# A change to a kernel

A Trainium2 kernel in raw Bass. Each change is traced through the code before it is run; then its result is given, and at the end why.

## The inputs

From the reference program:

~~~python
kernel_name = 'mk_perceiver_d1_seqx_r4_f44c73'
~~~

The reference program's inputs, by name, type and shape:

~~~text
x: float32 [16, 64, 512]
ctx_512: float32 [16, 1601, 128]
L0_xattn_Wq: float32 [512, 512]
L0_xattn_Wkv_expand: float32 [1024, 128]
L0_xattn_Wout: float32 [512, 512]
L0_attn_q_a_w: float32 [192, 512]
L0_attn_q_a_ln_w: float32 [192]
L0_attn_q_b_w: float32 [5120, 192]
L0_attn_kv_a_w: float32 [192, 512]
L0_attn_kv_a_ln_w: float32 [128]
L0_attn_kv_b_w: float32 [5120, 128]
L0_attn_o_w: float32 [512, 1280]
L0_ffn_gate_w: float32 [64, 512]
L0_ffn_gate_up_proj: float32 [64, 512, 384]
L0_ffn_down_proj: float32 [64, 192, 512]
L0_ffn_shared_gate_w: float32 [384, 512]
L0_ffn_shared_up_w: float32 [384, 512]
L0_ffn_shared_down_w: float32 [512, 384]
~~~

## The kernel

This version passes the check below. Parts that the changes do not touch are left out, as marked.

~~~python
from contextlib import ExitStack
import numpy as np
import concourse.bass as bass
from concourse import mybir
B, SQ, D = 16, 64, 512
TOK = B * SQ
P = 128
NT = TOK // P
KD = D // P
XH, XD, XL = 16, 32, 128
MH, DN, DR, DV = 20, 192, 64, 64
QR, KL = 192, 128
E, TOPK, CAP, FI = 64, 6, 128, 192
SI = 2 * FI
H3 = FI // 3
R = 4
# ... lines 17 to 19 left out
C_ID, C_MASK, C_BEFORE, C_IOTA, C_ONES = 0, 128, 256, 384, 512
C_COS, C_SIN, C_TOK = 640, 704, 768
C_SPARE, C_EPS5, C_EPS6, C_HEAD, C_COLS = 776, 777, 778, 779, 784
# ... lines 23 to 50 left out
        for lag, kind in ((1, "R"), (2, "T"), (3, "A")):
# ... lines 52 to 54 left out
def job(t, *names):
    return [("job", n, t) for n in names]
def keys(t, *groups):
    return [("K", ("A", g), t) for g in groups]
def second_and_next(t, cross=True, start=True):
    b = [(("B", k), t) for k in range(MH // 4)]
    a = [(("A", k), t + 1) for k in range(XH // 4)]
    if cross:
        units = [a[0], a[1], b[0], b[1], a[2], b[2], a[3], b[3], b[4]]
        between = {0: job(t, "r0", "l0"), 1: job(t, "l1", "v2_0") + keys(t + 1, 2), 2: job(t, "r1"), 3: job(t, "l2") + keys(t + 1, 3),
                   4: job(t, "r2"), 5: job(t, "l3"), 6: job(t, "l4"), 7: job(t, "v2_1"), 8: job(t, "v2_2")}
        if start:
# ... lines 67 to 76 stand in the diff
    o += attend(units, between)
    del o[o.index(("R",) + b[4]) + 1:]
    if start:
        o += job(t + 2, "xT", "v")
    o += [("T",) + b[3], ("A",) + (a[3] if cross else b[2])]
    o += [("T",) + b[4]] if cross else job(t, "d2") + [("T",) + b[4]]
    if cross:
        o += job(t + 1, "o")
    o += [("A",) + b[3], ("A",) + b[4]]
# ... lines 86 to 105 stand in the diff
    o += attend([(("A", k), 0) for k in range(XH // 4)],
                {1: keys(0, 2), 2: [("ctx", "ctx", 1)] + keys(0, 3) + job(0, "M0"), 3: job(0, "M1"), 4: job(0, "M2"), 5: job(0, "M3")})
    o += job(0, "M4", "M5", "M6", "M7")
    o += job(1, "xT", "v") + job(0, "o") + [("stat", "ln2", 0), ("norm", "ln2", 0)] + job(0, "x2T", "M8")
    return o + job(1, "k") + keys(1, 0, 1) + job(0, "a") + job(1, "q") + job(0, "M9")
O2_BEGIN = 6
# ... lines 112 to 118 stand in the diff
NJOBS, NUNITS = len(NTH["job"]), len(NTH["S"])
assert PER_LOOP["job"] % 2 == 0 and PER_LOOP["S"] % 6 == 0
def nth(kind, name, i, t):
    if type(i) is int:
# ... lines 123 to 126 left out
def build(nc, x, ctxT, consts, wqT, wkvT, woutT, waT, lnq, lnkv, wqb, wqrT, wkb, wvbT, woT,
          gateT, gate_up, down, sgT, suT, sdT, out):
    fp32, u32 = mybir.dt.float32, mybir.dt.uint32
    ALU, ACT, AX = mybir.AluOpType, mybir.ActivationFunctionType, mybir.AxisListType
    hold = ExitStack()
    with hold:
        x3n_rows = nc.dram_tensor("x3n_rows", [ROWS, D], fp32).ap()
# ... lines 134 to 136 left out
        cst = sb("cst", [P, C_COLS])
        x_all = sb("x_all", [P, NT, D])
        x3nT = sb("x3nT", [P, KD, TOK])
        small = sb("small", [P, 64])
        ARENA = 43700
        arena = sb("arena", [P, ARENA])
        used = [0]
        def take(*shape):
            n = int(np.prod(shape))
            v = arena[:, used[0]:used[0] + n]
            used[0] += n
            assert used[0] <= ARENA, used
            if len(shape) == 2:
                v = v.rearrange("p (a b) -> p a b", b=shape[1])
            elif len(shape) == 3:
                v = v.rearrange("p (a b c) -> p a b c", b=shape[1], c=shape[2])
            return v
# ... lines 154 to 159 left out
        dead_at_last_tile = used[0]
# ... lines 161 to 166 left out
        hid_first = take(SI // P, 512)
# ... lines 168 to 171 left out
        used[0] = mark
        WoT, v2, qr, c2T, ql = take(MH // 2, D), take(MH * DV), take(MH // 2, P), take(MH // 2, P), take(MH, P)
        qc0, qc1, klT = take(P), take(P), take(P)
        assert used[0] <= end_attention
        used[0] = 0
        WgT, WsgT, WsuT = take(KD, E), take(KD, SI), take(KD, SI)
        assert used[0] <= dead_at_last_two
# ... lines 179 to 198 stand in the diff
        scratch = take(NT * TOPK, E)
        used[0] = mark + NT * TOPK * P
        odd_sums = arena[:, used[0]:used[0] + NT * D].rearrange("p (a b) -> p a b", b=D)
        pair = take(NT * TOPK, 2, E)
# ... lines 203 to 210 left out
        mx8, sum8, rsum8 = small[:, 32:40], small[:, 40:48], small[:, 48:56]
        ident, mask = cst[:, C_ID:C_ID + P], cst[:, C_MASK:C_MASK + P]
# ... lines 213 to 215 left out
        job_bank, s_bank, t_bank, a_bank = (bank_pair(n) for n in ("job_bank", "s_bank", "t_bank", "a_bank"))
        PER = {}
        def sem(name, per=0):
            s = hold.enter_context(nc.semaphore(name))
            PER[name] = per
            return s, name
# ... lines 222 to 231 left out
        loaded = {n: sem(f"loaded_{n}") for n in (
# ... lines 233 to 235 left out
        copied = [sem(f"copied{k}") for k in range(2)]
# ... lines 237 to 244 left out
        av_ready, av_copied = sem("av_ready"), sem("av_copied")
        dve_chain = sem("dve_chain")
        rows_stored = sem("rows_stored")
        rows_gone = sem("rows_gone")
        zeros_stored = sem("zeros_stored")
        def bank_of(i, name, t):
            return job_bank[nth("job", name, i, t) % 2]
        def jobs(i, n):
            return n // 2 + 1 if type(i) is int else i * (PER_LOOP["job"] // 2) + (n // 2 + 1)
        def wait_filled(eng, i, name, t):
            n = nth("job", name, i, t)
            eng.wait_ge(filled[n % 2][0], jobs(i, n))
        def wait_copied(eng, i, *names, free_for=None):
            latest = {}
            if free_for is not None:
                n = nth("job", free_for[0], i, free_for[1]) - 2
                latest[n % 2] = n
            for name, t in names:
                n = nth("job", name, i, t)
                latest[n % 2] = max(n, latest.get(n % 2, n))
            for slot, n in sorted(latest.items()):
                if n >= 0:
                    eng.wait_ge(copied[slot][0], jobs(i, n))
        JOBS_IN = [(NJOBS + 1) // 2, NJOBS // 2]
# ... lines 269 to 272 left out
        def all_steps(eng, do):
            for kind, name, t in FIRST:
                do(0, kind, name, t)
            with eng.Fori(0, REPEATS) as i:
                for kind, name, t in LOOP:
# ... lines 278 to 293 stand in the diff
        gx_loaded = [sem(f"gx_loaded{r}", 16) for r in range(R)]
        gx_turned, gxT_copied = sem("gx_turned", R), sem("gxT_copied", R)
        gu_filled, silu_done, hid_ready = sem("gu_filled", R), sem("silu_done", R), sem("hid_ready", R)
        rows_copied = sem("rows_copied")
        eo_filled, eo_ready = sem("eo_filled", R), sem("eo_ready", R)
        added = [sem(f"added{k}", 8 * R) for k in range(2)]
        even_loaded = [sem(f"even_loaded{h}") for h in range(2)]
        odd_loaded = [sem(f"odd_loaded{t}") for t in range(NT)]
        out_ready = sem("out_ready")
        out_stored = sem("out_stored")
        block = hold.enter_context(nc.Block())
        @block.sync
        def _(sp):
            sp.sem_inc(rows_gone[0], 1)
            xt = x.rearrange("(t p) d -> p t d", p=P)
            sp.dma_start(cst[:], consts).then_inc(loaded["consts"][0], 16)
            sp.dma_start(x_all[:, 0], xt[:, 0]).then_inc(loaded["x0"][0], 16)
            sp.dma_start(ctxT_all[:, 0:2 * P], ctxT[:, 0:2 * P]).then_inc(loaded["ctx0"][0], 16)
            sp.dma_start(WkvT, wkvT).then_inc(loaded["wkv"][0], 16)
            sp.dma_start(WqT, wqT.rearrange("(k p) n -> p k n", p=P)).then_inc(loaded["wq"][0], 16)
            sp.dma_start(x_all[:, 1], xt[:, 1]).then_inc(loaded["x1"][0], 16)
            for c in range(2):
                h = slice(c * MH // 2, (c + 1) * MH // 2)
                for dst, src in ((wqb0[:, h], wqb[0:P, h]), (wkb0[:, h], wkb[0:P, h]),
                                 (wqb1[0:DN - P, h], wqb[P:DN, h]), (wkb1[0:DN - P, h], wkb[P:DN, h])):
                    sp.dma_start(dst, src).then_inc(loaded[f"qkb{c}"][0], 16)
            for name, dst, src in (
# ... lines 321 to 324 left out
                    ("x2", x_all[:, 2:NT], xt[:, 2:NT]), ("ctx2", ctxT_all[:, 2 * P:], ctxT[:, 2 * P:])):
                sp.dma_start(dst, src).then_inc(loaded[name][0], 16)
            wait_filled(sp, 0, "M9", 0)
            sp.dma_start(WoT, woT.rearrange("(k p) n -> p k n", p=P)).then_inc(loaded["wo"][0], 16)
# ... lines 329 to 334 stand in the diff
                    rows = x3n_rows[tokens(i, t), :]
                    sp.dma_start(rows, xn3).then_inc(rows_stored[0], 16)
                    sp.wait_ge(rows_stored[0], 16 * (t + 1) if type(i) is int else i * 32 + 16 * (t + 1))
                    sp.sem_inc(rows_gone[0], 1)
                if type(i) is int and (kind, t) == ("job", NT - 2):
                    if name == "aT":
                        wait_filled(sp, 0, "q", NT - 1)
                        wait_filled(sp, 0, "k", NT - 1)
                        sp.dma_start(WsgT, sgT.rearrange("(k p) n -> p k n", p=P)).then_inc(loaded["sg"][0], 16)
                        sp.dma_start(WsuT, suT.rearrange("(k p) n -> p k n", p=P)).then_inc(loaded["su"][0], 16)
                        sp.dma_start(WgT, gateT.rearrange("(k p) n -> p k n", p=P)).then_inc(loaded["gate"][0], 16)
# ... lines 346 to 368 stand in the diff
                for r in range(R):
                    sp.wait_ge(eo_filled[0], i * R + (r + 1 - R))
                    load_expert(i, r)
            sp.wait_ge(added[0][0], 16 * E // 2)
            for h in range(2):
                half = slice(h * NT // 2, (h + 1) * NT // 2)
                sp.dma_start(x_all[:, half], sums[0][h * TOK // 2:(h + 1) * TOK // 2].rearrange("(t p) d -> p t d", p=P)
                             ).then_inc(even_loaded[h][0], 16)
            sp.wait_ge(added[1][0], 16 * E // 2)
            for t in range(NT):
                sp.dma_start(odd_sums[:, t], sums[1][t * P:(t + 1) * P]).then_inc(odd_loaded[t][0], 16)
            for t in range(NT):
                sp.wait_ge(out_ready[0], t + 1)
                sp.dma_start(out[t * P:(t + 1) * P], x_all[:, t]).then_inc(out_stored[0], 16)
            sp.wait_ge(out_stored[0], 16 * NT)
        @block.gpsimd
        def _(pool):
# ... lines 386 to 389 left out
            pool.wait_ge(loaded["consts"][0], 16)
            pool.wait_ge(loaded["ctx0"][0], 16)
            def step(i, kind, name, t):
                if kind == "ctx":
                    if t + (type(i) is not int) > 0:
                        wait_filled(pool, i, "k", t - 1)
                        if type(i) is not int:
                            pool.wait_ge(loaded["ctx2"][0], 16)
                            stand()
                    nc.gpsimd.tensor_copy(ctx_cur, ctxT_all[:, tokens(i, t)]).then_inc(ctx_ready[0], 1)
                elif kind == "K":
# ... lines 401 to 407 left out
                    nc.gpsimd.tensor_tensor(
                        kz[:, hg % 2], kT[:, hg].unsqueeze(1).to_broadcast([P, 4, P]),
                        cst[:, C_HEAD:C_HEAD + 4].unsqueeze(2).to_broadcast([P, 4, P]), ALU.mult).then_inc(kz_ready[0], 1)
                elif kind == "R":
                    n = nth("S", name, i, t)
                    wait_unit(pool, rden_ready, name, i, t)
# ... lines 414 to 429 stand in the diff
                stand()
            def gather(i, r, n):
                pool.wait_ge(gx_turned[0], i * R + (r + 1 - R))
                rows_in_place(gather_rows[:, r:r + 1], i * R + r, n)
# ... lines 434 to 436 left out
            def add(i, r, n):
                pool.wait_ge(eo_ready[0], at(eo_ready, i, r + 1))
                rows_in_place(add_rows[:, r:r + 1], i * R + r, n)
                nc.gpsimd.indirect_dma_start(
                    sums[r % 2], bass.IndirectOffsetOnAxis(add_rows[:, r:r + 1], 0), eo[:, r], None,
                    compute_op=ALU.add).then_inc(added[r % 2][0], 16)
            pool.wait_ge(rows_known[0], 1)
# ... lines 444 to 462 left out
        def _(act):
            act.wait_ge(loaded["consts"][0], 16)
            def step(i, kind, name, t):
                def to(dst, src=None):
                    wait_filled(act, i, name, t)
                    n = nth("job", name, i, t)
                    return nc.scalar.copy(dst, job_bank[n % 2][:, :] if src is None else src).then_inc(copied[n % 2][0], 1)
# ... lines 470 to 483 left out
                elif kind == "A":
# ... lines 485 to 490 left out
                    last.then_inc(av_copied[0], 1)
                elif kind == "job":
                    if name[0] == "M":
                        n, m = nth("job", name, i, t), int(name[1])
                        bank = job_bank[n % 2][:, :].rearrange("p (a b c) -> p a b c", a=2, c=P)
                        wait_filled(act, i, name, t)
                        nc.scalar.copy(M0[:, 2 * m:2 * m + 2], bank[:, 0])
                        nc.scalar.copy(M1[0:QR - P, 2 * m:2 * m + 2], bank[0:QR - P, 1]).then_inc(copied[n % 2][0], 1)
# ... lines 499 to 502 left out
                    elif name == "a":
                        bank = bank_of(i, name, t)
                        wait_filled(act, i, name, t)
                        nc.scalar.activation(junk[:, 0:QR], bank[:, 0:QR], ACT.Square, accum_out=ss[:, 0:1])
                        nc.scalar.activation(junk[:, QR:QR + KL], bank[:, QR:QR + KL], ACT.Square, accum_out=ss[:, 1:2]).then_inc(rms_sum[0], 1)
# ... lines 508 to 517 stand in the diff
                    elif name[0] == "r":
                        m = int(name[1])
                        w = min(4, MH // 2 - 4 * m)
                        to(flat(qr[:, 4 * m:4 * m + w]), bank_of(i, name, t)[:, 0:w * P])
                    elif name[0] == "l" and int(name[1]) % 2 == 0:
                        m = int(name[1])
# ... lines 524 to 543 stand in the diff
                if type(i) is not int or i * R + r >= 2:
                    act.wait_ge(gu_filled[0], i * R + (r - 1))
                nc.scalar.copy(gxT[:, r % 2], t_bank[r % 2][:, :]).then_inc(gxT_copied[0], 1)
            def experts(i):
                for r in range(R):
# ... lines 549 to 553 left out
                    nc.scalar.activation(silu_e[0:H3, r % 2], s_bank[r % 2][0:H3, 0:3 * P], ACT.Silu).then_inc(silu_done[0], 1)
            act.wait_ge(table_turned[0], 1)
# ... lines 556 to 561 left out
        def _(dve):
            for n in ("consts", "x0"):
                dve.wait_ge(loaded[n][0], 16)
# ... lines 565 to 570 left out
            def step(i, kind, name, t):
                in_loop = type(i) is not int
                def chained(ins):
                    links[0] += 1
                    ins.then_inc(dve_chain[0], 1)
                    dve.wait_ge(dve_chain[0], i * LINKS_PER_LOOP + links[0] if in_loop else links[0])
# ... lines 577 to 580 left out
                def to(dst, src=None):
                    wait_filled(dve, i, name, t)
                    n = nth("job", name, i, t)
                    nc.vector.tensor_copy(dst, job_bank[n % 2][:, :] if src is None else src).then_inc(copied[n % 2][0], 1)
# ... lines 585 to 593 left out
                elif kind == "norm":
# ... lines 595 to 598 left out
                    dst = {"ln1": xn1, "ln2": xn2, "ln3": xn3}[name]
                    nc.vector.tensor_scalar(dst, residual(i, t), mv[name][:, 0:1], rstd[name],
                                            ALU.subtract, ALU.mult).then_inc(ln_done[name][0], 1)
                elif kind == "S":
# ... lines 603 to 610 left out
                    nc.vector.tensor_scalar(nmx[:, n % 3], mx[:, n % 3], -scale_of[name[0]], None, ALU.mult).then_inc(masked_ready[0], 1)
                elif kind == "R":
                    n = nth("S", name, i, t)
                    wait_unit(dve, exp_done, name, i, t)
                    nc.vector.reciprocal(rden[:, n % 3], den[:, n % 3]).then_inc(rden_ready[0], 1)
                elif kind == "T":
# ... lines 617 to 619 left out
                    nc.vector.tensor_copy(flat(probsT[:, n % 2]), t_bank[n % 2][:, :]).then_inc(pT_copied[0], 1)
                elif kind == "job":
                    bank, slot = bank_of(i, name, t), nth("job", name, i, t) % 2
# ... lines 623 to 627 left out
                        to(flat(xnT))
                    elif name == "q":
                        to(flat(qT))
                    elif name[0] == "l" and int(name[1]) % 2 == 1:
# ... lines 632 to 641 stand in the diff
                        nc.vector.tensor_tensor(x_all[:, m], x_all[:, m], bank[:, :], ALU.add).then_inc(copied[slot][0], 1)
                    elif name in ("o", "o2"):
                        wait_filled(dve, i, name, t)
                        nc.vector.tensor_tensor(residual(i, t), residual(i, t), bank[:, :], ALU.add).then_inc(copied[slot][0], 1)
                    elif name == "a":
# ... lines 647 to 657 left out
                        nc.vector.tensor_scalar(an[:, QR:QR + KL], bank[:, QR:QR + KL], rrms[:, 1:2], None, ALU.mult).then_inc(copied[slot][0], 1)
                    elif name == "aT":
                        wait_filled(dve, i, name, t)
                        nc.vector.tensor_scalar(qc0, bank[:, 0:P], lnq0, None, ALU.mult)
                        nc.vector.tensor_scalar(qc1[0:QR - P], bank[0:QR - P, P:2 * P], lnq1[0:QR - P], None, ALU.mult)
# ... lines 663 to 668 stand in the diff
                step(0, kind, name, t)
            assert links[0] == FIRST_LINKS
            for n in ("lnq0", "lnq1", "lnkv", "x2"):
                dve.wait_ge(loaded[n][0], 16)
            dve.wait_ge(zeros_ready[0], 2)
            with dve.Fori(0, REPEATS) as i:
                for kind, name, t in LOOP:
                    step(i, kind, name, t)
# ... lines 677 to 743 stand in the diff
                g = silu_e[0:H3, r % 2].rearrange("p (m t) -> p m t", t=P)
                u = s_bank[r % 2][H3:2 * H3, 0:3 * P].rearrange("p (m t) -> p m t", t=P)
                nc.vector.tensor_tensor(hid_e[0:H3, r % 2].rearrange("p (m t) -> p m t", t=P), g[:, 0:3:2], u[:, 0:3:2], ALU.mult)
                nc.vector.tensor_tensor(hid_e[H3:2 * H3, r % 2, 0:P], g[:, 1], u[:, 1], ALU.mult).then_inc(hid_ready[0], 1)
            def output(i, r):
# ... lines 749 to 753 left out
                nc.vector.tensor_scalar(eo[:, r], job_bank[r % 2][:, :], w, None, ALU.mult).then_inc(eo_ready[0], 1)
# ... lines 755 to 763 left out
            for t in range(NT):
                dve.wait_ge(even_loaded[t // (NT // 2)][0], 16)
                dve.wait_ge(odd_loaded[t][0], 16)
                nc.vector.tensor_tensor(x_all[:, t], x_all[:, t], odd_sums[:, t], ALU.add).then_inc(out_ready[0], 1)
        @block.tensor
        def _(pe):
            mm = nc.tensor.matmul
            met = set()
            def loads(*names):
                for n in names:
                    if n not in met:
                        met.add(n)
                        pe.wait_ge(loaded[n][0], 16 * (4 if n[:3] == "qkb" else 1))
            def job(i, name, t):
                n = nth("job", name, i, t)
                bank, slot = job_bank[n % 2], n % 2
                def ready(*names):
                    wait_copied(pe, i, *((m, t) for m in names), free_for=(name, t))
# ... lines 782 to 812 left out
                elif name == "o":
                    loads("wout")
                    ready()
                    wait_unit(pe, av_copied, ("A", XH // 4 - 1), i, t)
# ... lines 817 to 838 left out
                elif name[0] == "l":
                    ready("aT")
                    for j in range(4):
                        h, o = 4 * int(name[1]) + j, bank[:, j * P:(j + 1) * P]
                        mm(o, M0[:, h], qc0, start=True, stop=False)
                        last = mm(o, M1[0:QR - P, h], qc1[0:QR - P], start=False, stop=True)
                elif name == "o2":
# ... lines 846 to 865 stand in the diff
                    job(i, name, t)
                elif kind == "begin":
                    pe.wait_ge(loaded["wo"][0], 16)
                    wait_copied(pe, i, free_for=("o2", t))
                    wait_unit(pe, av_copied, ("B", MH // 4 - 2), i, t)
                    for k in range(O2_BEGIN):
                        mm(bank_of(i, "o2", t)[:, :], c2T[:, k], WoT[:, k], start=k == 0, stop=False)
                elif kind == "S":
# ... lines 874 to 881 left out
                    else:
                        if hg == 0:
                            wait_copied(pe, i, ("q", t))
                        pe.wait_ge(kz_ready[0], t * 4 + hg + 1 if type(i) is int else i * 8 + (t * 4 + hg + 1))
# ... lines 886 to 894 left out
                elif kind == "A":
                    n, (which, hg) = nth("S", name, i, t), name
                    wait_unit(pe, pT_copied, name, i, t)
                    wait_unit(pe, av_copied, name, i, t, behind=2)
# ... lines 899 to 902 left out
                    for j in range(4):
                        h = 4 * hg + j
                        if which == "B":
                            o = a_bank[n % 2][DV * (j % 2):DV * (j % 2) + DV, j // 2 * P:j // 2 * P + P]
                            last = mm(o, v2[:, h * DV:(h + 1) * DV], probsT[:, n % 2, j], start=True, stop=True)
                        else:
# ... lines 909 to 914 stand in the diff
            for n in ("wvb", "qr0", "qr1"):
                pe.wait_ge(loaded[n][0], 16)
            with pe.Fori(0, REPEATS) as i:
                for kind, name, t in LOOP:
# ... lines 919 to 960 stand in the diff
                if type(i) is not int or i * R + r >= 2:
                    pe.wait_ge(gxT_copied[0], i * R + (r - 1))
                for k in range(KD):
                    last = nc.tensor.transpose(t_bank[r % 2][:, k * P:(k + 1) * P], gx[:, r, k * P:(k + 1) * P], ident)
                last.then_inc(gx_turned[0], 1)
            def gate_and_up(i, r):
                pe.wait_ge(w_loaded[r][0], at(w_loaded[r], i, 64))
# ... lines 968 to 976 left out
            def down_product(i, r):
# ... lines 978 to 983 left out
                mm(job_bank[r % 2][:, :], hid_e[0:H3, r % 2, P:2 * P], wd1[0:H3, r], start=False, stop=True).then_inc(eo_filled[0], 1)
            def experts(i):
                for r in range(R):
                    if type(i) is not int or i * R + r + 1 < E:
                        turn(i, r + 1)
# ... lines 989 to 994 stand in the diff
            with pe.Fori(1, E // R - 1) as i:
                experts(i)
            experts(E // R - 1)
# ... lines 998 to 1026 left out
~~~

## The check

Each version is built for the chip and then run in the instruction-level simulator with its race detector on. The run must end, and the outputs must be finite and agree with the reference within bounds. A version can fail by a data race, a semaphore race, a deadlock, NaN or inf, wrong values, a read of memory that it has not written, or a refusal by the build. The simulator fills memory that was never written with NaN and refuses most reads of bytes that still belong to an earlier tile.

## Change 1, to the kernel above

~~~diff
--- before.py
+++ after.py
@@ -67,10 +67,10 @@
             between[4] = between[4] + [("stat", "ln1", t + 2)]
             between[5] = [("norm", "ln1", t + 2)] + between[5]
         else:
-            between[5] = between[5] + job(t, "g0", "g1", "g2")
+            between[5] = between[5] + job(t, "g00", "g01", "g02")
     else:
         units = b
-        between = {0: job(t, "l1", "v2_0"), 1: job(t, "r1", "l2"), 2: job(t, "r2", "l3", "v2_1"), 3: job(t, "l4", "d1"), 4: job(t, "v2_2")}
+        between = {0: job(t, "l1", "v2_0", "gl0"), 1: job(t, "r1", "l2"), 2: job(t, "r2", "l3", "v2_1", "gt0") + [("exps", 0, t)], 3: job(t, "l4", "d1"), 4: job(t, "v2_2")}
     o = job(t, "aT") + (job(t, "d0", "r0", "l0") if not cross else [])
     if start:
         o.append(("ctx", "ctx", t + 2))
@@ -86,20 +86,26 @@
     if cross:
         o += [("stat", "ln2", t + 1), ("norm", "ln2", t + 1)]
         if not start:
-            o += job(t, "u0")
+            o += job(t, "u00")
+    else:
+        o.append(("top", 0, t))
     o.append(("begin", "o2", t))
     if cross:
         o += job(t + 1, "x2T")
     o += job(t, "o2") + [("stat", "ln3", t)]
-    o += job(t + 2, "k") + keys(t + 2, 0, 1) if start else job(t, "u1" if cross else "d3")
+    o += job(t + 2, "k") + keys(t + 2, 0, 1) if start else job(t, "u01" if cross else "d3")
     if cross:
         o += job(t + 1, "a")
     o.append(("norm", "ln3", t))
     if start:
         o += job(t + 2, "q")
     elif cross:
-        o += job(t, "u2")
+        o += job(t, "u02")
     return o + job(t, "x3T")
+def last_steps(t):
+    o = job(t, "gl1", "g10", "gt1") + [("exps", 1, t)] + job(t, "g11", "g12") + [("top", 1, t)] + job(t, "u10", "u11")
+    o += [("rank", None, t)] + job(t, "u12", "d4") + [("slots", k, t) for k in range(NT)] + [("turn", None, t)]
+    return o + job(t, "d5", "d6", "d7")
 def first_steps():
     o = [("stat", "ln1", 0), ("norm", "ln1", 0), ("ctx", "ctx", 0)] + job(0, "v", "k") + keys(0, 0, 1) + job(0, "xT", "q")
     o += [("stat", "ln1", 1), ("norm", "ln1", 1)]
@@ -112,7 +118,7 @@
 REPEATS = 3
 FIRST = first_steps()
 LOOP = second_and_next(0) + second_and_next(1)
-LAST = second_and_next(6, start=False) + second_and_next(7, cross=False, start=False)
+LAST = second_and_next(6, start=False) + second_and_next(7, cross=False, start=False) + last_steps(7)
 ALL = FIRST + [(k, n, t + 2 * i) for i in range(REPEATS) for k, n, t in LOOP] + LAST
 NTH = {kind: {(n, t): c for c, (n, t) in enumerate((n, t) for k, n, t in ALL if k == kind)} for kind in ("job", "S")}
 PER_LOOP = {kind: sum(k == kind for k, _, _ in LOOP) for kind in ("job", "S")}
@@ -179,20 +185,20 @@
         used[0] = dead_at_last_two
         WsdT = take(SI // P, D)
         assert used[0] <= dead_at_last_two + KD * D
-        hid_second, silu_s = take(SI // P, 512), take(2, 512)
+        lgT, lg, ex = take(TOK), take(NT, E), take(NT, E)
+        top_w, top_i, top_f = take(NT, 8), take(NT, 8).bitcast(u32), take(NT, 8)
+        choice, chosen_by = take(NT * TOPK, E), take(NT, E)
+        hid_second = take(SI // P, 512)
         assert used[0] <= dead_at_last_tile
+        used[0] = dead_at_last_tile
         wgu, wd0, wd1 = take(R, KD, 2 * FI), take(R, D), take(R, D)
-        choice_at = used[0]
         gx, gxT, eo = take(R, D), take(2, D), take(R, D)
-        choice = arena[:, choice_at:choice_at + NT * TOPK * E].rearrange("p (a b) -> p a b", b=E)
         silu_e, hid_e = take(2, 3 * P), take(2, 2 * P)
         idx_w = take(2, E)
         spare = take(E)
         gather_rows, add_rows = take(R).bitcast(u32), take(R).bitcast(u32)
         row_of = take(E).bitcast(u32)
-        lgT, lg, ex = take(TOK), take(NT, E), take(NT, E)
-        top_w, top_i, top_f = take(NT, 8), take(NT, 8).bitcast(u32), take(NT, 8)
-        chosen_by, before, rank_of = take(NT, E), take(NT, E), take(NT * TOPK)
+        before, rank_of = take(NT, E), take(NT * TOPK)
         mark = used[0]
         hot = take(NT * TOPK, P)
         used[0] = mark
@@ -278,16 +284,11 @@
                     do(i, kind, name, t)
             for kind, name, t in LAST:
                 do(0, kind, name, t)
-        gate_filled, gate_copied = sem("gate_filled"), sem("gate_copied")
-        logits_ready = sem("logits_ready")
-        lg_shifted, lg_exp = sem("lg_shifted"), sem("lg_exp")
-        up_filled, up_silu, up_done = sem("up_filled"), sem("up_silu"), sem("up_done")
-        down_filled, down_added = sem("down_filled"), sem("down_added")
+        lg_exp, choice_ready = sem("lg_exp"), sem("choice_ready")
         before_ready, pos_filled = sem("before_ready"), sem("pos_filled")
-        choice_ready, pair_ready, hot_ready = sem("choice_ready"), sem("pair_ready"), sem("hot_ready")
+        pair_ready, hot_ready = sem("pair_ready"), sem("hot_ready")
         table_filled, table_copied, table_turned = sem("table_filled"), sem("table_copied"), sem("table_turned")
         rows_known = sem("rows_known")
-        route_chain = sem("route_chain")
         pool_chain = sem("pool_chain")
         sums_stored = sem("sums_stored")
         w_loaded = [sem(f"w_loaded{r}", 64) for r in range(R)]
@@ -329,6 +330,13 @@
             sp.wait_ge(zeros_ready[0], 2)
             for rows in (x3n_rows[TOK:ROWS], sums[0][TOK:ROWS], *(sums[1][k * P:(k + 1) * P] for k in range(ROWS // P))):
                 sp.dma_start(rows, zeros).then_inc(zeros_stored[0], 16)
+            def load_expert(i, r):
+                e = i * R + r
+                sp.dma_start(wgu[:, r], gate_up[bass.ds(e, 1)].rearrange("o (k p) n -> p (o k) n", p=P)).then_inc(w_loaded[r][0], 16)
+                rows = down[bass.ds(e, 1)].rearrange("o (f m) n -> m (o f) n", m=3)
+                for m in range(3):
+                    dst = wd1[0:H3, r] if m == 2 else wd0[m * H3:(m + 1) * H3, r]
+                    sp.dma_start(dst, rows[m]).then_inc(w_loaded[r][0], 16)
             def step(i, kind, name, t):
                 if (kind, name) == ("norm", "ln3"):
                     sp.wait_ge(ln_done["ln3"][0], tiles(i, t))
@@ -346,23 +354,13 @@
                     elif name == "o2":
                         wait_filled(sp, 0, "o", NT - 1)
                         sp.dma_start(WsdT, sdT.rearrange("(k p) n -> p k n", p=P)).then_inc(loaded["sd"][0], 16)
+                if (kind, name) == ("job", "x3T") and type(i) is int and t == NT - 1:
+                    wait_copied(sp, 0, ("o2", t), ("x3T", t))
+                    for r in range(R):
+                        load_expert(0, r)
             all_steps(sp, step)
-            for k in range(2):
-                sp.wait_ge(copied[k][0], JOBS_IN[k])
-            def load_expert(i, r):
-                e = i * R + r
-                sp.dma_start(wgu[:, r], gate_up[bass.ds(e, 1)].rearrange("o (k p) n -> p (o k) n", p=P)).then_inc(w_loaded[r][0], 16)
-                rows = down[bass.ds(e, 1)].rearrange("o (f m) n -> m (o f) n", m=3)
-                for m in range(3):
-                    dst = wd1[0:H3, r] if m == 2 else wd0[m * H3:(m + 1) * H3, r]
-                    sp.dma_start(dst, rows[m]).then_inc(w_loaded[r][0], 16)
-            for r in range(R):
-                load_expert(0, r)
             for h in range(2):
-                if h == 0:
-                    wait_copied(sp, 0, *((f"d{m}", NT - 1) for m in range(NT // 2)))
-                else:
-                    sp.wait_ge(down_added[0], NT // 2)
+                wait_copied(sp, 0, *((f"d{m}", NT - 1) for m in range(h * NT // 2, (h + 1) * NT // 2)))
                 sp.dma_start(sums[0][h * TOK // 2:(h + 1) * TOK // 2].rearrange("(t p) d -> p t d", p=P),
                              x_all[:, h * NT // 2:(h + 1) * NT // 2]).then_inc(sums_stored[0], 16)
             with sp.Fori(1, E // R) as i:
@@ -414,16 +412,17 @@
                     nc.gpsimd.tensor_tensor(
                         probs[:, n % 3], probs[:, n % 3], rden[:, n % 3, :].unsqueeze(2).to_broadcast([P, 4, P]),
                         ALU.mult).then_inc(norm_done[0], 1)
+                elif type(i) is int and (kind, name, t) in (("job", "x3T", NT - 1), ("top", 1, NT - 1)):
+                    half = int(kind == "top")
+                    if half == 0:
+                        wait_copied(pool, 0, ("o2", t), ("x3T", t))
+                    pool.wait_ge(choice_ready[0], half + 1)
+                    for k in range(half * NT // 2, (half + 1) * NT // 2):
+                        of = slice(k * TOPK, (k + 1) * TOPK)
+                        nc.gpsimd.tensor_scalar(pair[:, of, 0], choice[:, of], cst[:, C_TOK + k:C_TOK + k + 1], None, ALU.mult)
+                        nc.gpsimd.tensor_tensor(pair[:, of, 1], choice[:, of], top_w[:, k, 0:TOPK].unsqueeze(2).to_broadcast([P, TOPK, E]),
+                                                ALU.mult).then_inc(pair_ready[0], 1)
             all_steps(pool, step)
-            pool.wait_ge(choice_ready[0], 1)
-            for t in range(NT):
-                nc.gpsimd.tensor_scalar(
-                    pair[:, t * TOPK:(t + 1) * TOPK, 0], choice[:, t * TOPK:(t + 1) * TOPK],
-                    cst[:, C_TOK + t:C_TOK + t + 1], None, ALU.mult)
-                last = nc.gpsimd.tensor_tensor(
-                    pair[:, t * TOPK:(t + 1) * TOPK, 1], choice[:, t * TOPK:(t + 1) * TOPK],
-                    top_w[:, t, 0:TOPK].unsqueeze(2).to_broadcast([P, TOPK, E]), ALU.mult)
-            last.then_inc(pair_ready[0], 1)
             def rows_in_place(dst, e, n):
                 nc.gpsimd.tensor_copy(dst, row_of[:, bass.ds(e, 1)]).then_inc(rows_copied[0], 1)
                 pool.wait_ge(rows_copied[0], n + 1)
@@ -508,10 +507,14 @@
                         act.wait_ge(rms_sum[0], tiles(i, t))
                         nc.scalar.activation(rms[:, 0:1], ss[:, 0:1], ACT.Sqrt, bias=eps6, scale=1.0 / QR)
                         nc.scalar.activation(rms[:, 1:2], ss[:, 1:2], ACT.Sqrt, bias=eps6, scale=1.0 / KL).then_inc(rms_std[0], 1)
-                    elif name[0] == "g":
+                    elif name[0:2] == "gl":
+                        h = int(name[2])
+                        to(lgT[0:E, h * 512:(h + 1) * 512], bank_of(i, name, t)[0:E, :])
+                    elif name[0] == "g" and name[1] != "t":
                         wait_filled(act, i, name, t)
                         n = nth("job", name, i, t)
-                        nc.scalar.activation(hid_first[:, int(name[1])], job_bank[n % 2][:, :], ACT.Silu).then_inc(copied[n % 2][0], 1)
+                        hid = (hid_first, hid_second)[int(name[1])]
+                        nc.scalar.activation(hid[:, int(name[2])], job_bank[n % 2][:, :], ACT.Silu).then_inc(copied[n % 2][0], 1)
                     elif name in ("v2_0", "v2_1"):
                         m = int(name[3])
                         to(v2[:, m * 512:(m + 1) * 512])
@@ -524,20 +527,14 @@
                         to(flat(ql[:, 4 * m:4 * m + 4]))
                     elif name == "x3T":
                         to(x3nT[:, :, tokens(i, t)], bank_of(i, name, t)[:, :].rearrange("p (k t) -> p k t", t=P))
+                elif kind == "exps":
+                    of = slice(name * NT // 2, (name + 1) * NT // 2)
+                    wait_copied(act, i, (f"gt{name}", t))
+                    nc.scalar.activation(ex[:, of], lg[:, of], ACT.Exp).then_inc(lg_exp[0], 1)
+                elif kind == "turn":
+                    act.wait_ge(table_filled[0], 1)
+                    nc.scalar.copy(silu_e[:, 0, 0:P], a_bank[1][:, 0:P]).then_inc(table_copied[0], 1)
             all_steps(act, step)
-            for n in range(2):
-                act.wait_ge(gate_filled[0], n + 1)
-                nc.scalar.copy(lgT[0:E, n * 512:(n + 1) * 512], job_bank[n][0:E, :]).then_inc(gate_copied[0], 1)
-            for n in range(SI // P):
-                act.wait_ge(up_filled[0], n + 1)
-                if n >= 2:
-                    act.wait_ge(up_done[0], n - 1)
-                nc.scalar.activation(silu_s[:, n % 2], [s_bank, t_bank][n % 2][0][:, :], ACT.Silu).then_inc(up_silu[0], 1)
-                if n == 0:
-                    act.wait_ge(lg_shifted[0], 1)
-                    nc.scalar.activation(ex, lg, ACT.Exp).then_inc(lg_exp[0], 1)
-            act.wait_ge(table_filled[0], 1)
-            nc.scalar.copy(silu_e[:, 0, 0:P], a_bank[1][:, 0:P]).then_inc(table_copied[0], 1)
             def turned(i, r):
                 i, r = i + r // R, r % R
                 act.wait_ge(gx_turned[0], at(gx_turned, i, r + 1))
@@ -632,10 +629,18 @@
                         m = int(name[1])
                         to(flat(ql[:, 4 * m:4 * m + 4]))
                     elif name[0] == "u":
-                        m = int(name[1])
-                        wait_copied(dve, i, (f"g{m}", t))
+                        hid, m = (hid_first, hid_second)[int(name[1])], int(name[2])
+                        wait_copied(dve, i, (f"g{name[1:]}", t))
                         wait_filled(dve, i, name, t)
-                        nc.vector.tensor_tensor(hid_first[:, m], hid_first[:, m], bank[:, :], ALU.mult).then_inc(copied[slot][0], 1)
+                        nc.vector.tensor_tensor(hid[:, m], hid[:, m], bank[:, :], ALU.mult).then_inc(copied[slot][0], 1)
+                    elif name[0:2] == "gt":
+                        h = int(name[2])
+                        of = slice(h * NT // 2, (h + 1) * NT // 2)
+                        logits = bank[:, 0:NT // 2 * E].rearrange("p (t e) -> p t e", e=E)
+                        wait_filled(dve, i, name, t)
+                        chained(nc.vector.tensor_reduce(mx8[:, of], logits, AX.X, ALU.max))
+                        nc.vector.tensor_tensor(lg[:, of], logits, mx8[:, of].unsqueeze(2).to_broadcast([P, NT // 2, E]),
+                                                ALU.subtract).then_inc(copied[slot][0], 1)
                     elif name[0] == "d":
                         m = int(name[1])
                         wait_filled(dve, i, name, t)
@@ -663,6 +668,52 @@
                         nc.vector.tensor_scalar(klT, bank[:, 2 * P:3 * P], lnk, None, ALU.mult)
                         nc.vector.tensor_copy(krz[0:DR, 0], bank[0:DR, 3 * P:4 * P])
                         nc.vector.tensor_copy(krz[DR:2 * DR, 1], bank[DR:2 * DR, 3 * P:4 * P]).then_inc(copied[slot][0], 1)
+                elif kind == "top":
+                    half = range(name * NT // 2, (name + 1) * NT // 2)
+                    of = slice(half.start, half.stop)
+                    dve.wait_ge(lg_exp[0], name + 1)
+                    chained(nc.vector.tensor_reduce(sum8[:, of], ex[:, of], AX.X, ALU.add))
+                    chained(nc.vector.reciprocal(rsum8[:, of], sum8[:, of]))
+                    chained(nc.vector.tensor_tensor(lg[:, of], ex[:, of], rsum8[:, of].unsqueeze(2).to_broadcast([P, NT // 2, E]), ALU.mult))
+                    for k in half:
+                        last = nc.vector.max(top_w[:, k], lg[:, k])
+                    chained(last)
+                    for k in half:
+                        last = nc.vector.max_index(top_i[:, k], top_w[:, k], lg[:, k])
+                    chained(last)
+                    chained(nc.vector.tensor_copy(top_f[:, of], top_i[:, of]))
+                    for k in half:
+                        last = nc.vector.tensor_tensor(
+                            choice[:, k * TOPK:(k + 1) * TOPK], cst[:, C_IOTA:C_IOTA + E].unsqueeze(1).to_broadcast([P, TOPK, E]),
+                            top_f[:, k, 0:TOPK].unsqueeze(2).to_broadcast([P, TOPK, E]), ALU.is_equal)
+                    last.then_inc(choice_ready[0], 1)
+                    dve.wait_ge(choice_ready[0], name + 1)
+                    chained(nc.vector.tensor_reduce(chosen_by[:, of], choice[:, half.start * TOPK:half.stop * TOPK].rearrange(
+                        "p (t k) e -> p t e k", k=TOPK), AX.X, ALU.add))
+                    if name == 1:
+                        chained(nc.vector.memset(before[:, 0], 0.0))
+                        for k in range(1, NT):
+                            last = nc.vector.tensor_tensor(before[:, k], before[:, k - 1], chosen_by[:, k - 1], ALU.add)
+                            if k < NT - 1:
+                                chained(last)
+                        last.then_inc(before_ready[0], 1)
+                elif kind == "rank":
+                    dve.wait_ge(pos_filled[0], 1)
+                    for k in range(NT):
+                        last = nc.vector.tensor_tensor(
+                            scratch[:, k * TOPK:(k + 1) * TOPK], choice[:, k * TOPK:(k + 1) * TOPK],
+                            a_bank[0][:, k * E:(k + 1) * E].unsqueeze(1).to_broadcast([P, TOPK, E]), ALU.mult)
+                    chained(last)
+                    chained(nc.vector.tensor_reduce(rank_of, scratch, AX.X, ALU.add))
+                elif kind == "slots":
+                    for n in range(name * TOPK, (name + 1) * TOPK):
+                        last = nc.vector.tensor_scalar(hot[:, n], cst[:, C_IOTA:C_IOTA + P], rank_of[:, n:n + 1], None, ALU.is_equal)
+                    last.then_inc(hot_ready[0], 1)
+                elif kind == "turn":
+                    dve.wait_ge(table_turned[0], 1)
+                    chained(nc.vector.tensor_copy(idx_w.rearrange("p a b -> p (a b)"), a_bank[1][:, P:2 * P]))
+                    chained(nc.vector.tensor_scalar(spare, idx_w[:, 0], 0.0, cst[:, C_SPARE:C_SPARE + 1], ALU.is_equal, ALU.mult))
+                    nc.vector.scalar_tensor_tensor(row_of, idx_w[:, 0], -1.0, spare, ALU.add, ALU.add).then_inc(rows_known[0], 1)
             for kind, name, t in FIRST:
                 if (kind, name, t) == ("stat", "ln1", 1):
                     dve.wait_ge(loaded["x1"][0], 16)
@@ -677,67 +728,6 @@
             links[0] = FIRST_LINKS + REPEATS * LINKS_PER_LOOP
             for kind, name, t in LAST:
                 step(0, kind, name, t)
-            count = [0]
-            def link(ins):
-                count[0] += 1
-                ins.then_inc(route_chain[0], 1)
-                dve.wait_ge(route_chain[0], count[0])
-            def bc8(v8):
-                return v8.unsqueeze(2).to_broadcast([P, NT, E])
-            def shared_product(n):
-                dve.wait_ge(up_silu[0], n + 1)
-                nc.vector.tensor_tensor(hid_second[:, n], silu_s[:, n % 2],
-                                        [s_bank, t_bank][n % 2][1][:, :], ALU.mult).then_inc(up_done[0], 1)
-            dve.wait_ge(logits_ready[0], 1)
-            logits = a_bank[0][:, :].rearrange("p (t e) -> p t e", e=E)
-            link(nc.vector.tensor_reduce(mx8, logits, AX.X, ALU.max))
-            nc.vector.tensor_tensor(lg, logits, bc8(mx8), ALU.subtract).then_inc(lg_shifted[0], 1)
-            shared_product(0)
-            dve.wait_ge(lg_exp[0], 1)
-            link(nc.vector.tensor_reduce(sum8, ex, AX.X, ALU.add))
-            link(nc.vector.reciprocal(rsum8, sum8))
-            link(nc.vector.tensor_tensor(lg, ex, bc8(rsum8), ALU.mult))
-            for t in range(NT):
-                last = nc.vector.max(top_w[:, t], lg[:, t])
-            link(last)
-            shared_product(1)
-            for t in range(NT):
-                last = nc.vector.max_index(top_i[:, t], top_w[:, t], lg[:, t])
-            link(last)
-            link(nc.vector.tensor_copy(top_f, top_i))
-            for t in range(NT):
-                last = nc.vector.tensor_tensor(
-                    choice[:, t * TOPK:(t + 1) * TOPK], cst[:, C_IOTA:C_IOTA + E].unsqueeze(1).to_broadcast([P, TOPK, E]),
-                    top_f[:, t, 0:TOPK].unsqueeze(2).to_broadcast([P, TOPK, E]), ALU.is_equal)
-            last.then_inc(choice_ready[0], 1)
-            dve.wait_ge(choice_ready[0], 1)
-            link(nc.vector.tensor_reduce(chosen_by, choice.rearrange("p (t k) e -> p t e k", k=TOPK), AX.X, ALU.add))
-            shared_product(2)
-            link(nc.vector.memset(before[:, 0], 0.0))
-            for t in range(1, NT):
-                last = nc.vector.tensor_tensor(before[:, t], before[:, t - 1], chosen_by[:, t - 1], ALU.add)
-                if t < NT - 1:
-                    link(last)
-            last.then_inc(before_ready[0], 1)
-            dve.wait_ge(pos_filled[0], 1)
-            for t in range(NT):
-                last = nc.vector.tensor_tensor(
-                    scratch[:, t * TOPK:(t + 1) * TOPK], choice[:, t * TOPK:(t + 1) * TOPK],
-                    a_bank[0][:, t * E:(t + 1) * E].unsqueeze(1).to_broadcast([P, TOPK, E]), ALU.mult)
-            link(last)
-            link(nc.vector.tensor_reduce(rank_of, scratch, AX.X, ALU.add))
-            for n in range(NT * TOPK):
-                last = nc.vector.tensor_scalar(hot[:, n], cst[:, C_IOTA:C_IOTA + P], rank_of[:, n:n + 1], None, ALU.is_equal)
-                if n % TOPK == TOPK - 1:
-                    last.then_inc(hot_ready[0], 1)
-            for m in range(NT // 2):
-                t = NT // 2 + m
-                dve.wait_ge(down_filled[0], m + 1)
-                nc.vector.tensor_tensor(x_all[:, t], x_all[:, t], [s_bank, t_bank][m % 2][m // 2][:, :], ALU.add).then_inc(down_added[0], 1)
-            dve.wait_ge(table_turned[0], 1)
-            link(nc.vector.tensor_copy(idx_w.rearrange("p a b -> p (a b)"), a_bank[1][:, P:2 * P]))
-            link(nc.vector.tensor_scalar(spare, idx_w[:, 0], 0.0, cst[:, C_SPARE:C_SPARE + 1], ALU.is_equal, ALU.mult))
-            nc.vector.scalar_tensor_tensor(row_of, idx_w[:, 0], -1.0, spare, ALU.add, ALU.add).then_inc(rows_known[0], 1)
             def expert(i, r):
                 dve.wait_ge(silu_done[0], at(silu_done, i, r + 1))
                 dve.wait_ge(eo_filled[0], i * R + max(r - 1, 0) if type(i) is int and i == 0 else i * R + (r - 1))
@@ -846,20 +836,31 @@
                     wait_unit(pe, av_copied, ("B", MH // 4 - 1), i, t)
                     for k in range(O2_BEGIN, MH // 2):
                         last = mm(bank[:, :], c2T[:, k], WoT[:, k], start=False, stop=k == MH // 2 - 1)
+                elif name[0:2] == "gl":
+                    loads("gate")
+                    ready()
+                    h = int(name[2])
+                    for k in range(KD):
+                        last = mm(bank[0:E, :], WgT[:, k], x3nT[:, k, h * 512:(h + 1) * 512], start=k == 0, stop=k == KD - 1)
+                elif name[0:2] == "gt":
+                    h = int(name[2])
+                    ready(f"gl{h}")
+                    for k in range(NT // 2):
+                        last = nc.tensor.transpose(bank[:, k * E:(k + 1) * E], lgT[0:E, h * 512 + k * P:h * 512 + (k + 1) * P], cst[0:E, C_ID:C_ID + E])
                 elif name[0] in "gu":
                     loads("sg", "su")
                     ready()
-                    m, w = int(name[1]), WsgT if name[0] == "g" else WsuT
+                    h, m, w = int(name[1]), int(name[2]), WsgT if name[0] == "g" else WsuT
                     for k in range(KD):
-                        last = mm(bank[:, :], w[:, k, m * P:(m + 1) * P], x3nT[:, k, 0:512], start=k == 0, stop=k == KD - 1)
+                        last = mm(bank[:, :], w[:, k, m * P:(m + 1) * P], x3nT[:, k, h * 512:(h + 1) * 512], start=k == 0, stop=k == KD - 1)
                 elif name[0] == "d":
                     loads("sd")
-                    if name == "d0":
-                        wait_copied(pe, i, *((f"u{m}", NT - 2) for m in range(SI // P)))
+                    h, m = divmod(int(name[1]), NT // 2)
+                    if m == 0:
+                        wait_copied(pe, i, *((f"u{h}{k}", NT - 2 + h) for k in range(SI // P)))
                     ready()
-                    m = int(name[1])
                     for k in range(SI // P):
-                        last = mm(bank[:, :], hid_first[:, k, m * P:(m + 1) * P], WsdT[:, k], start=k == 0, stop=k == SI // P - 1)
+                        last = mm(bank[:, :], (hid_first, hid_second)[h][:, k, m * P:(m + 1) * P], WsdT[:, k], start=k == 0, stop=k == SI // P - 1)
                 last.then_inc(filled[slot][0], 1)
             def step(i, kind, name, t):
                 if kind == "job":
@@ -909,6 +910,21 @@
                             last = mm(a_bank[n % 2][XD * j:XD * (j + 1), 0:P], v[:, t % 2, h * XD:(h + 1) * XD],
                                       probsT[:, n % 2, j], start=True, stop=True)
                     last.then_inc(av_ready[0], 1)
+                elif kind == "rank":
+                    pe.wait_ge(before_ready[0], 1)
+                    pe.wait_ge(av_copied[0], NUNITS)
+                    mm(a_bank[0][:, :], cst[:, C_BEFORE:C_BEFORE + P], chosen_by.rearrange("p t e -> p (t e)"), start=True, stop=False)
+                    mm(a_bank[0][:, :], cst[:, C_ONES:C_ONES + P], before.rearrange("p t e -> p (t e)"), start=False, stop=True).then_inc(pos_filled[0], 1)
+                elif kind == "slots":
+                    pe.wait_ge(pair_ready[0], name + 1)
+                    pe.wait_ge(hot_ready[0], name + 1)
+                    for n in range(name * TOPK, (name + 1) * TOPK):
+                        last = mm(a_bank[1][:, 0:P], pair[:, n].rearrange("p a e -> p (a e)"), hot[:, n], start=n == 0, stop=n == NT * TOPK - 1)
+                    if name == NT - 1:
+                        last.then_inc(table_filled[0], 1)
+                elif kind == "turn":
+                    pe.wait_ge(table_copied[0], 1)
+                    nc.tensor.transpose(a_bank[1][:, P:2 * P], silu_e[:, 0, 0:P], ident).then_inc(table_turned[0], 1)
             pe.wait_ge(loaded["consts"][0], 16)
             for kind, name, t in FIRST:
                 step(0, kind, name, t)
@@ -919,42 +935,6 @@
                     step(i, kind, name, t)
             for kind, name, t in LAST:
                 step(0, kind, name, t)
-            for k in range(2):
-                pe.wait_ge(copied[k][0], JOBS_IN[k])
-            pe.wait_ge(loaded["gate"][0], 16)
-            for n in range(2):
-                for k in range(KD):
-                    last = mm(job_bank[n][0:E, :], WgT[:, k], x3nT[:, k, n * 512:(n + 1) * 512], start=k == 0, stop=k == KD - 1)
-                last.then_inc(gate_filled[0], 1)
-            pe.wait_ge(gate_copied[0], 2)
-            pe.wait_ge(av_copied[0], NUNITS)
-            for t in range(NT):
-                last = nc.tensor.transpose(a_bank[0][:, t * E:(t + 1) * E], lgT[0:E, t * P:(t + 1) * P], cst[0:E, C_ID:C_ID + E])
-            last.then_inc(logits_ready[0], 1)
-            for n in range(SI // P):
-                if n >= 2:
-                    pe.wait_ge(up_done[0], n - 1)
-                for b, w in enumerate((WsgT, WsuT)):
-                    for k in range(KD):
-                        last = mm([s_bank, t_bank][n % 2][b][:, :], w[:, k, n * P:(n + 1) * P],
-                                  x3nT[:, k, 512:TOK], start=k == 0, stop=k == KD - 1)
-                last.then_inc(up_filled[0], 1)
-            pe.wait_ge(before_ready[0], 1)
-            mm(a_bank[0][:, :], cst[:, C_BEFORE:C_BEFORE + P], chosen_by.rearrange("p t e -> p (t e)"), start=True, stop=False)
-            mm(a_bank[0][:, :], cst[:, C_ONES:C_ONES + P], before.rearrange("p t e -> p (t e)"), start=False, stop=True).then_inc(pos_filled[0], 1)
-            pe.wait_ge(up_done[0], SI // P)
-            for m in range(NT // 2):
-                for k in range(SI // P):
-                    last = mm([s_bank, t_bank][m % 2][m // 2][:, :], hid_second[:, k, m * P:(m + 1) * P], WsdT[:, k], start=k == 0, stop=k == SI // P - 1)
-                last.then_inc(down_filled[0], 1)
-            pe.wait_ge(pair_ready[0], 1)
-            for n in range(NT * TOPK):
-                if n % TOPK == 0:
-                    pe.wait_ge(hot_ready[0], n // TOPK + 1)
-                last = mm(a_bank[1][:, 0:P], pair[:, n].rearrange("p a e -> p (a e)"), hot[:, n], start=n == 0, stop=n == NT * TOPK - 1)
-            last.then_inc(table_filled[0], 1)
-            pe.wait_ge(table_copied[0], 1)
-            nc.tensor.transpose(a_bank[1][:, P:2 * P], silu_e[:, 0, 0:P], ident).then_inc(table_turned[0], 1)
             def turn(i, r):
                 i, r = i + r // R, r % R
                 pe.wait_ge(gx_loaded[r][0], at(gx_loaded[r], i, 16))
@@ -989,6 +969,8 @@
                     gate_and_up(i, r)
                     if type(i) is not int or i * R + r > 0:
                         down_product(i, r - 1)
+            for k in range(2):
+                pe.wait_ge(copied[k][0], JOBS_IN[k])
             pe.wait_ge(rows_known[0], 1)
             turn(0, 0)
             experts(0)
~~~

### Trace

1. Hunks in diff order.
 - Schedule: renames `g0..g2`/`u0..u2` to `g00..`/`u00..`; adds `gl0`, `gt0`, `exps`, `top` to tile 7; adds `last_steps(7)` after its `x3T`.
 - Arena: `lgT, lg, ex, top_*, choice, chosen_by, hid_second` move below `dead_at_last_tile`; `wgu` starts at it.
 - Semaphores: gate, up, down, route and logits ones go; `choice_ready`, `lg_exp` stay.
 - SP: expert loads move to the `x3T` step of tile 7; the JOBS_IN wait goes.
 - Pool: `pair` is made in two halves, with `pair_ready` counted per tile.
 - ACT: `gl`, `g`, `exps`, `turn` steps; the old tail goes.
 - DVE: `u`, `gt`, `top`, `rank`, `slots`, `turn` steps; the old tail goes.
 - PE: `gl`, `gt`, `g/u`, `d`, `rank`, `slots`, `turn`; the JOBS_IN wait moves from before the gate product to before `rows_known`.

2. Schedule and counts. `LOOP` uses `cross=True, start=True`, so neither `top`, `u00` nor `g00` enters it; PER_LOOP and the chained links per loop keep their values. `nth` is keyed by (name, t), and every new job name is distinct at its tile (`gl0`, `gl1`, `g10`, `u10`, `d4`...). Closes.

3. Arena sizes. SI = 384, so WsdT is 1536 words and fits the 2048 asserted. From `dead_at_last_two` the new run is 1536+1024+512+512+192+3072+512+1536 = 8896 words. Above `dead_at_last_tile`, up to the end of `pair`: 10240+5120+1544+560 = 17464, then +6144+6144 = 29752. With ARENA = 43700, `dead_at_last_tile` must be at most 13948. Its value is set in lines left out, so the total cannot be formed. No printed line shows an overflow.

4. Does the earlier `wgu` load hit live bytes? SP does `wait_copied(sp, 0, ("o2", t), ("x3T", t))` for t = 7 first. PE issues `d3` before `x3T(7)`, so hid_first, c2T and WoT have been read by the time x3T is filled. `xn3` has been stored behind SP's own `rows_stored` wait. Closes on the printed lines.

5. Pool. At (`job`,`x3T`,7) half = 0 and `choice_ready` >= 1 is needed; at (`top`,1,7) it is 2. `pair_ready` climbs by 1 per tile to 8, and PE's `slots` k waits for k+1 of it and of `hot_ready`. For k = 0, 3, 7 the waits are 1, 4, 8, matching. Each of these semaphores has one incrementing engine. Operands are all in SBUF, which GpSimd needs.

6. DVE `gt0`: the first reduction reads one PSUM input, the subtract one PSUM and one SBUF input; the Trainium skill's PSUM page allows at most one tensor input from PSUM. `lg[:, 0:4]` is written with the `copied` increment; ACT waits `gt0` copied, writes `ex[:, 0:4]`, increments `lg_exp` to 1; `top` 0 waits 1, `top` 1 waits 2. `before` is chained tile by tile. No cycle: PE's `gt0` needs only `gl0` copied, and ACT meets `gl0` before `exps` 0.

7. Now the PE reads. `gl0` reads `x3nT[:, k, 0:512]`, tiles 0 to 3, filled by ACT's `x3T` copies many jobs earlier; later `copied` waits on the PE have passed those jobs. Closed by `ready()`'s n-2 waits over the intervening jobs.

8. `gl1` reads `x3nT[:, k, 512:1024]`, tiles 4 to 7. Who writes columns 896:1024? ACT at `x3T` of tile 7: `to(x3nT[:, :, tokens(i, t)], ...)`, an ACT copy out of the job bank that increments `copied[slot]`. Which PE line waits for that copy before `gl1`?

9. The order is `return o + job(t, "x3T")` for tile 7, then `last_steps(7)` beginning `job(t, "gl1", ...)`. So if `x3T(7)` is job N, `gl1(7)` is job N+1, with nothing between them on the PE. The branch runs `loads("gate")`, already met at `gl0`, then `ready()` with no names. `ready` is `wait_copied(pe, i, *((m, t) for m in names), free_for=(name, t))`, and with no names only `n = nth(...) - 2` enters `latest`: job N-1, in gl1's own slot. Job N lies in the other slot, so its `copied` count is not waited on.

10. Could waiting for job N-1 imply the copy of job N? Job N-1's copy needs only job N-1 to be filled; the x3T copy needs x3T's transposes to fill its bank, then ACT to run. Job N-1 precedes it. Even where ACT copies both, its in-order queue puts N after N-1, the wrong direction. So the PE, having just issued the four x3T transposes, goes on to `mm(bank[0:E, :], WgT[:, k], x3nT[:, k, 512:1024], ...)`, while ACT reads PSUM and writes columns 896:1024 of all four k. The PE's write and ACT's read are in different PSUM banks; the conflict is on `x3nT` in SBUF. The skill's architecture page says engines run in parallel and meet only through semaphores.

11. Did the old code order this? Yes: `pe.wait_ge(copied[k][0], JOBS_IN[k])` for both slots stood directly before the gate product. In the new code these lines sit after all of LAST. Nothing replaces them ahead of `gl1`. By contrast `g10`, job after next in order, waits n-2 and so covers x3T, but gl1 has already been issued.

12. Remaining places. `d4` waits `u10..u12` at t = 7 by `NT - 2 + h` = 7. `d0` waits u00..u02 at 6. `rank` waits `av_copied` = NUNITS before reusing `a_bank[0]`. `turn` waits `table_copied` before transposing. The x_all halves are stored after d0-d3 and d4-d7 are copied. These hold.

13. Weighing: one unordered pair remains, ACT's write of tile 7 of `x3nT` against PE's `gl1` read. It is there on every schedule, since no semaphore joins the two. The columns had never been written before, so a fault seen as an unwritten read or NaN is also conceivable, but the forecast is the race detector naming this access pair.

Verdict before the run: it fails with a data race (chance of passing: 4 in 100).

### Result

The version failed with a data race.

~~~text
RaceCondition: Single-core race (core 0)
WRITE(x3nT) without proper synchronization with prior op READ(x3nT) which is PE instruction #1997, but this WRITE is only synchronized with PE instructions through #1996.
Prior Instruction I-4272 :  PE Matmult wait:S[copied0]>=95 out=[dt.float32@job_bank0_set:[[512, 64], [1, 512]]] in=[dt.float32@x3nT_set+512:[[4096, 128], [1, 512]], dt.float32@arena_set:[[43700, 128], [1, 64]]] start_tensor_calc=True stop_tensor_calc=False tile_size=(128, 64) tile_position=(0, 0) 
Current Instruction I-1350 : ACT TensorCopy wait:S[filled1]>=95 out=[dt.float32@x3nT_set+896:[[4096, 128], [1024, 4], [1, 128]]] in=[dt.float32@job_bank1_set:[[512, 128], [1, 512]]]  update:S[copied1]++1
~~~

## Trying a fix

Steps 8 to 11 found this fault. PE instruction #1997 is `gl1` reading `x3nT_set+512` behind only `copied0`>=95, job 188; I-1350 is job 189, `x3T` of tile 7, writing from column 896. A repair must make `gl1` alone wait for that copy.

~~~diff
--- before.py
+++ after.py
@@ -839,5 +839,8 @@
                 elif name[0:2] == "gl":
                     loads("gate")
-                    ready()
+                    if name == "gl1":
+                        ready("x3T")
+                    else:
+                        ready()
                     h = int(name[2])
                     for k in range(KD):
~~~

The named wait adds `copied1`>=95 beside `copied0`>=95, so all four column blocks are in place before `gl1` reads them. ACT's copy needs only `x3T` filled, which the PE has already issued, so no cycle arises; `gl0`, which stands before `x3T` of tile 7, keeps its old wait. Counts and space are unchanged. The remaining risk is a second fault hidden behind this one, chiefly in the moved arena tiles, whose neighbours are in left-out lines. Chance of passing: 85 in 100.

The patched version passed the check.

The pass confirms that the named wait on `x3T` closes the reported pair and that no further fault shows in the simulator; the patched version was not run on a chip. The patch cures the fault. It gives up only the overlap of the start of `gl1` with tile 7's `x3T` copy, which the data do not allow; `gl0` and the rest of the change stay as they were. The printed lines show no other place to mend.

## Why change 1 failed

The deciding rule is the code's: `wait_copied` called with `free_for` alone counts the job two back, so a job that reads its immediate predecessor's copy must name it or be ordered behind it by another wait. The old tail waited for both `copied` semaphores at `JOBS_IN` before the gate product. That wait still stands behind `LAST`, but the gate product now runs inside `LAST`. A chip could be harmed too: tile 7's logits could come from columns not yet written. That is not run.

The trace in hindsight. The forecast was right, and by the true cause. Step 9 decided it: an empty `ready()` waits only for job N-1, in the slot of `gl1`, and leaves job N, in the other slot, uncounted. Step 11 rightly named the `JOBS_IN` wait as the earlier protection. Two details are off: step 1 lists `hid_second` among the tensors moved below `dead_at_last_tile`, where the old assert already held it, and step 6 says that `gt0` needs only `gl0` copied, though `free_for` also makes it wait for the job two back, `l3`; that adds no cycle. Step 3 rested on left-out lines for `dead_at_last_tile`; the build went through, so the arena fits. Step 13's doubt, an unwritten read or NaN met first, is settled: the race was reported. The patched version's pass bears out, for the simulator, the steps on `pair`, `rank` and the expert loads.

To carry over. When tail work guarded by one wait on all copies becomes numbered jobs, check each job that reads its immediate predecessor's output: a wait that only frees its own bank covers the job two back, not the one just before.
